# A change to a kernel

A Trainium2 kernel in raw Bass. Each change is traced through the code before it is run; then its result is given, and at the end why.

## The inputs

The reference program's inputs, by name, type and shape:

~~~text
x: float32 [3125, 256]
src: int32 [50000]
dst: int32 [50000]
edge_weight: float32 [50000]
L0_gnn_W_self: float32 [3, 256, 256]
L0_gnn_W_neigh: float32 [3, 256, 256]
L0_gnn_bias: float32 [3, 256]
L0_ffn_Wg: float32 [256, 8]
L0_ffn_bg: float32 [8]
L0_ffn_bias: float32 [8]
L0_ffn_W1: float32 [8, 256, 512]
L0_ffn_b1: float32 [8, 512]
L0_ffn_W2: float32 [8, 512, 256]
L0_ffn_b2: float32 [8, 256]
L1_gnn_W1: float32 [256, 256]
L1_gnn_b1: float32 [256]
L1_gnn_W2: float32 [512, 256]
L1_gnn_b2: float32 [256]
L1_gnn_Wl: float32 [512, 256]
L1_gnn_bl: float32 [256]
L1_gnn_root_idx: int32 [128]
L1_ffn_router_w1: float32 [256, 128]
L1_ffn_router_b1: float32 [128]
L1_ffn_router_w2: float32 [128, 6]
L1_ffn_router_b2: float32 [6]
L1_ffn_expert_w1: float32 [6, 256, 256]
L1_ffn_expert_b1: float32 [6, 256]
L1_ffn_expert_w2: float32 [6, 256, 256]
L1_ffn_expert_b2: float32 [6, 256]
L1_ffn_expert_w3: float32 [6, 256, 256]
L1_ffn_expert_b3: float32 [6, 256]
L2_gnn_W: float32 [256, 256]
L2_gnn_att_src: float32 [1, 4, 64]
L2_gnn_att_dst: float32 [1, 4, 64]
L2_gnn_bias: float32 [256]
L2_ffn_router_w: float32 [32, 256]
L2_ffn_router_b: float32 [32]
L2_ffn_W1: float32 [32, 256, 64]
L2_ffn_b1: float32 [32, 64]
L2_ffn_W2: float32 [32, 64, 256]
L2_ffn_b2: float32 [32, 256]
L3_gnn_theta_w: float32 [256, 256]
L3_gnn_theta_b: float32 [256]
L3_gnn_phi_w: float32 [256, 256]
L3_gnn_phi_b: float32 [256]
L3_ffn_sW1: float32 [256, 256]
L3_ffn_sb1: float32 [256]
L3_ffn_sW2: float32 [256, 128]
L3_ffn_sb2: float32 [128]
L3_ffn_sW3: float32 [128, 256]
L3_ffn_sb3: float32 [256]
L3_ffn_eW1: float32 [4, 256, 128]
L3_ffn_eb1: float32 [4, 128]
L3_ffn_eW2: float32 [4, 128, 64]
L3_ffn_eb2: float32 [4, 64]
L3_ffn_eW3: float32 [4, 64, 256]
L3_ffn_eb3: float32 [4, 256]
L3_ffn_gW: float32 [256, 4]
L3_ffn_gb: float32 [4]
~~~

## The kernel

This version passes the check below. Parts that the changes do not touch are left out, as marked.

~~~python
import concourse.bass as bass
import numpy as np
from concourse import mybir
from contextlib import ExitStack
F32, I32, U32, U16, BF16 = mybir.dt.float32, mybir.dt.int32, mybir.dt.uint32, mybir.dt.uint16, mybir.dt.bfloat16
ALU = mybir.AluOpType
ACT = mybir.ActivationFunctionType
AX = mybir.AxisListType.X
N, E, D = 3125, 50000, 256
NB, BLOCKS = 125, 25
TE = 128
GT = 4
# ... lines 13 to 16 left out
RT = RG * GT
GW = 260
HEADS, HD = 4, 64
YW = GW + HEADS
# ... lines 21 to 30 left out
NO_EDGE = TILES * TE
# ... lines 32 to 40 left out
def clear(nc, signals):
    with nc.Block() as block:
        @block.gpsimd
        def _(pool):
            for s in signals.by_name.values():
# ... lines 46 to 57 stand in the diff
        rows = take(4 * wide).rearrange("p (n c j) -> p n c j", n=4, j=TE)
        nxt_f = cut(take(wide))
        bar = cut(take(wide // 2).bitcast(BF16))
# ... lines 61 to 71 stand in the diff
        coefficients = take(2 * STEP)[0:1].rearrange("p (n i) -> p n i", n=2)
        parts = take(2 * BLOCKS * STEP)[0:1].rearrange("p (n d i) -> p n d i", n=2, i=STEP)
        words = take(BLOCKS)[0:1]
# ... lines 75 to 81 stand in the diff
        chosen = take(4 * VISITS_SHOWN * GT).rearrange("p (c v) -> p c v", c=4)
        DST, SRC, WGT, LAST = range(4)
        def in_rows(eng, tile, dram, shift, signal):
            for c in range(3):
                at = shift + c * 128 * TE
                eng.dma_start(tile[:, c, :], dram[at:at + 128 * TE].rearrange("(p j) -> p j", j=TE)).then_inc(signal, 16)
            at = shift + 3 * 128 * TE
            full = (E - at) // TE
            eng.dma_start(tile[0:full, 3, :], dram[at:at + full * TE].rearrange("(p j) -> p j", j=TE)).then_inc(signal, 16)
            at += full * TE
            eng.dma_start(tile[full:full + 1, 3, 0:E - at], dram[at:E].rearrange("(p j) -> p j", p=1)).then_inc(signal, 16)
        block = ctx.enter_context(nc.Block())
        @block.gpsimd
        def _(pool):
            pool.memset(m.ident[:, :], 0.0).then_inc(S("ident0"), 1)
            pool.wait_ge(S("ident0"), 1)
            pool.affine_select(out=m.ident[:, :], in_=m.ident[:, :], compare_op=ALU.not_equal, fill=1.0, base=0,
                               pattern=[[-1, 128]], channel_multiplier=1).then_inc(S("ident"), 1)
            pool.iota(m.iota[:, :], pattern=[[1, 128]], base=0, channel_multiplier=0,
                      allow_small_or_imprecise_dtypes=True).then_inc(S("iota"), 1)
            pool.iota(m.nodes[:, :], pattern=[[NB, BLOCKS]], base=0, channel_multiplier=1,
                      allow_small_or_imprecise_dtypes=True).then_inc(S("nodes"), 1)
            pool.iota(lanes, pattern=[[128, 4]], base=0, channel_multiplier=1,
# ... lines 105 to 110 stand in the diff
            pool.affine_select(out=sp, in_=sp, compare_op=ALU.not_equal, fill=1.0, base=0,
# ... lines 112 to 117 stand in the diff
            in_rows(sp, src_i, a["src"], 0, S("src_in"))
            in_rows(sp, rows[:, WGT], a["edge_weight"], 0, S("wgt_in"))
            sp.wait_ge(S("src_16"), 2)
            for n in range(2):
                for c, full in enumerate([128, 128, 128, 8]):
                    at = c * 128 * TE
                    sp.dma_start(m.src_rows[n, at:at + full * TE].rearrange("(p j) -> p j", j=TE), src_16[0:full, n, c, :])\
# ... lines 125 to 128 left out
            sp.wait_ge(S("bar"), 2)
            sp.dma_start(m.bars[0:1].rearrange("(p j) -> p j", p=1), bar0[0:1, 0:1]).then_inc(S("bars_out"), 16)
            for c in range(3):
                at = 1 + c * 128 * TE
                sp.dma_start(m.bars[at:at + 128 * TE].rearrange("(p j) -> p j", j=TE), bar[:, c, :]).then_inc(S("bars_out"), 16)
# ... lines 134 to 139 stand in the diff
            nc.vector.memset(nxt_i[:, :, :], N - 1 - NOWHERE).then_inc(S("filled"), 1)
            nc.vector.memset(src_i[:, :, :], N - 1).then_inc(S("filled"), 1)
            nc.vector.memset(rows[:, WGT], 0.0).then_inc(S("filled"), 1)
            nc.vector.memset(empty, LOWEST).then_inc(S("empty"), 1)
# ... lines 144 to 146 left out
            nc.vector.memset(m.ones[:, :], 1.0).then_inc(S("ones"), 1)
            nc.vector.memset(m.eps[:, :], 1e-5).then_inc(S("ones"), 1)
            nc.vector.memset(m.turns[:, :], 1).then_inc(S("glo0"), 1)
            nc.vector.memset(m.fr[:, :], 0).then_inc(S("glo0"), 1)
            nc.vector.memset(one_row[:, :], 1.0).then_inc(S("glo0"), 1)
            for n, factors in enumerate([[1.0 - 4096.0] + [-4096.0 * 2 ** i for i in range(3)] + [4096.0 * 8],
# ... lines 153 to 158 stand in the diff
            nc.vector.tensor_scalar(nxt_f[:, :, :], nxt_i[:, :, :], -1.0, float(N - 1), ALU.mult, ALU.add).then_inc(S("nxt_f"), 1)
            dve.wait_ge(S("src_in"), 80)
            nc.vector.tensor_scalar(rows[:, SRC], src_i[:, :, :], -1.0, float(N - 1), ALU.mult, ALU.add).then_inc(S("src_f"), 1)
            dve.wait_ge(S("src_f"), 1)
# ... lines 163 to 165 left out
            nc.vector.tensor_scalar(src_hi[:, :, :], src_i[:, :, :], 7, None, ALU.arith_shift_right).then_inc(S("src_parts"), 1)
            dve.wait_ge(S("src_parts"), 2)
            nc.vector.tensor_copy(src_16[:, 0], src_lo[:, :, :]).then_inc(S("src_16"), 1)
            nc.vector.tensor_copy(src_16[:, 1], src_hi[:, :, :]).then_inc(S("src_16"), 1)
            dve.wait_ge(S("dst_f"), 1)
            dve.wait_ge(S("nxt_f"), 1)
# ... lines 172 to 193 stand in the diff
            c.link(nc.vector.tensor_tensor_scan(ready[:, :], begun[:, 1:25], begun[:, 1:25], float(STEP), ALU.max, ALU.max))
            c.link(nc.vector.scalar_tensor_tensor(ready[:, :], m.iota[0:1, 0:24], float(STEP), ready[:, :], ALU.mult, ALU.add))
            c.link(nc.vector.tensor_scalar(begun[:, 1:25], ready[:, :], float(STEP), None, ALU.add))
            c.link(nc.vector.tensor_scalar(begun[:, 0:1], need[:, 0:1], float(STEP), None, ALU.max))
# ... lines 198 to 201 left out
            c.link(nc.vector.tensor_scalar(after[:, 0:23], ready[:, 1:24], float(VISITS), 65536.0, ALU.min, ALU.mult))
            c.link(nc.vector.tensor_tensor(begun[:, 0:24], begun[:, 0:24], after[:, :], ALU.add))
            c.link(nc.vector.tensor_copy(turns[:, 0:24, 0], begun[:, 0:24]))
            c.link(nc.vector.tensor_copy(in_turn[:, OPENING], m.iota[0:1, 0:STEP]))
            c.link(nc.vector.tensor_tensor(in_turn[:, 0:24], ready[:, :].unsqueeze(2).to_broadcast([1, 24, STEP]),
# ... lines 207 to 218 stand in the diff
            dve.wait_ge(S("coefficients"), 2 * STEP)
            every = VISITS_MAX + BLOCKS * STEP
            nc.vector.tensor_scalar(over[0:25, 0:every], m.bank[6][0:25, 0:every], ends[0:25, 1:2], None, ALU.is_ge).then_inc(S("over"), 1)
            nc.vector.tensor_scalar(over[0:25, every:NUMBERS], m.bank[6][0:25, every:NUMBERS], ends[0:25, 0:1], None, ALU.is_ge)\
                .then_inc(S("over"), 1)
            dve.wait_ge(S("ended"), 1)
            c = Chain(dve, S("visit_steps"), 0, VISIT_ROWS + 3)
# ... lines 226 to 232 left out
            c.link(nc.vector.tensor_tensor(number[:, 0:every], number[:, 0:every], ended[:, 0:every], ALU.subtract))
            c.link(nc.vector.tensor_scalar(number[:, 0:every], number[:, 0:every], float(GROUPS - 1), None, ALU.min))
            c.link(nc.vector.scalar_tensor_tensor(by_tile(tile_row), of_visits(number), float(GT),
# ... lines 236 to 247 left out
            c = Chain(dve, S("word_steps"), 0, 8)
            c.link(nc.vector.tensor_tensor(late(parts[:, 1]), late(by_turn(number)), early(by_turn(number)), ALU.subtract))
# ... lines 250 to 259 left out
                dve.wait_ge(S("columns"), n + 1)
                nc.vector.tensor_copy(out[:, :], m.bank[bank][:, 0:TILES]).then_inc(S("columns_out"), 1)
            for n, (out, bank) in enumerate([(m.node_v, 1), (m.weight_v, 3)]):
                dve.wait_ge(S("columns_v"), n + 1)
# ... lines 264 to 277 stand in the diff
                    t = nc.tensor.transpose(m.bank[1 + n][:, c * 128:(c + 1) * 128], rows[:, n, c, :], m.ident[:, :])
                t.then_inc(S("columns"), 1)
            pe.wait_ge(S("numbers"), 1)
            nc.tensor.matmul(m.bank[6][0:25, 0:NUMBERS], one_row[:, 0:25], number, start=True, stop=True).then_inc(S("numbers_across"), 1)
            pe.wait_ge(S("over"), 2)
            nc.tensor.matmul(m.bank[7][0:1, 0:NUMBERS], m.ones[0:25, :], over[0:25, :], start=True, stop=True).then_inc(S("ended"), 1)
            pe.wait_ge(S("visit_steps"), VISIT_ROWS)
            nc.tensor.matmul(m.bank[0][:, 0:VISITS_SHOWN * GT], one_row, tile_row, start=True, stop=True).then_inc(S("tiles_across"), 1)
            for n, bank, signal, count in [(DST, 1, "dst_f", 1), (WGT, 3, "wgt_in", 80)]:
                pe.wait_ge(S(signal), count)
# ... lines 288 to 291 left out
                if n == DST:
# ... lines 293 to 295 left out
class Chain:
    def __init__(self, eng, signal, t, steps):
        self.eng, self.counter, self.t, self.steps, self.done = eng, signal, t, steps, 0
    def link(self, ins):
        self.done += 1
        ins.then_inc(self.counter, 1)
        self.eng.wait_ge(self.counter, self.t * self.steps + self.done)
    def end(self):
        assert self.done == self.steps, (self.done, self.steps)
def norm_stats(nc, m, S, dve, t, rows, name="norm"):
    c = Chain(dve, S(name + "_steps"), t, 2)
    dve.sem_inc(S("turn"), 1)
    c.link(nc.vector.bn_stats(m.st[:, :], rows))
    dve.sem_inc(S("turn"), 1)
    c.link(nc.vector.bn_aggr(m.mv[:, :], m.st[:, :]))
    c.end()
def norm_rows(nc, m, S, dve, t, rows, name="norm", to=None, free=()):
# ... lines 313 to 315 left out
    to = m.xn if to is None else to
    nc.vector.tensor_scalar(to[:, :], rows, m.mv[:, 0:1], m.rs[:, :], ALU.subtract, ALU.mult).then_inc(S(name + "_xn"), 1)
def norm_dve(nc, m, S, dve, t, rows, name="norm"):
    norm_stats(nc, m, S, dve, t, rows, name)
    norm_rows(nc, m, S, dve, t, rows, name)
def norm_act(nc, m, S, act, t, name="norm"):
    act.wait_ge(S(name + "_steps"), t * 2 + 2)
    nc.scalar.activation(m.ln[:, :], m.mv[:, 1:2], ACT.Ln, bias=m.eps[:, :]).then_inc(S(name + "_ln"), 1)
    act.wait_ge(S(name + "_ln"), t + 1)
    nc.scalar.activation(m.rs[:, :], m.ln[:, :], ACT.Exp, scale=-0.5).then_inc(S(name + "_rs"), 1)
def turn_pe(nc, m, S, pe, t, name="norm", of=None):
    xn = m.xn if of is None else of
    pe.wait_ge(S(name + "_xn"), t + 1)
    nc.tensor.transpose(m.bank[3][:, 0:NB], xn[:, 0:128], m.ident[0:NB, 0:NB])
    nc.tensor.transpose(m.bank[3][:, NB:2 * NB], xn[:, 128:256], m.ident[0:NB, 0:NB]).then_inc(S(name + "_turned"), 1)
def turn_act(nc, m, S, act, t, name="norm", to=None, primed=0):
    to = m.xt if to is None else to
    act.wait_ge(S(name + "_turned"), t + (1 + primed))
    nc.scalar.copy(to[:, :, :], m.bank[3][:, 0:2 * NB].rearrange("p (k n) -> p k n", k=2)).then_inc(S(name + "_xt"), 1)
def product(nc, out, xt, w, signal):
    k = w.shape[1]
    for j in range(k):
        last = nc.tensor.matmul(out, xt[:, j, :], w[:, j, :], start=(j == 0), stop=(j == k - 1))
    last.then_inc(signal, 1)
def first_store(act, m, S, signals=("stored",)):
    for i, signal in enumerate(signals):
        act.dma_start(m.primer[i:i + 1, 0:1], m.ident[0:1, 0:1]).then_inc(S(signal), 16)
def store_act(nc, m, S, act, t, psum, width, table, signal, per_block=1):
    act.wait_ge(S(signal), t + 1)
    act.wait_ge(S("stored"), t * 16 * per_block + 16)
    nc.scalar.copy(m.stage[:, 0:width], psum).then_inc(S("stage"), 1)
    act.wait_ge(S("stage"), t + 2)
    act.dma_start(table[bass.ds(t * NB, NB), :], m.stage[:, 0:width]).then_inc(S("stored"), 16)
def router_steps(experts, softmax, top):
    return 1 + (5 if softmax else 0) + (9 if top == 2 else 3) + (2 if experts < 8 else 0)
def router_start(nc, m, S, dve, t, logits, bias, experts, softmax, top, logits_read=None):
    c = Chain(dve, S("router_steps"), t, router_steps(experts, softmax, top))
    wide = max(experts, 8)
# ... lines 354 to 358 left out
    if logits_read:
        dve.sem_inc(S(logits_read), 1)
    if softmax:
        dve.sem_inc(S("turn"), 1)
# ... lines 363 to 365 left out
def router_pick(nc, m, S, dve, t, c, experts, softmax, top):
    wide, pick = max(experts, 8), m.lg
# ... lines 368 to 373 left out
    dve.sem_inc(S("turn"), 1)
    c.link(nc.vector.max(m.v8[:, :], pick[:, 0:wide]))
    dve.sem_inc(S("turn"), 1)
# ... lines 377 to 394 left out
    nc.vector.tensor_tensor(m.c[:, 0:experts], m.c1[:, 0:experts], m.c2[:, 0:experts], ALU.add).then_inc(S("weights"), 1)
# ... lines 396 to 400 left out
def router_exp(nc, m, S, act, t, experts):
    act.wait_ge(S("router_steps"), t * router_steps(experts, True, 2) + (2 if experts < 8 else 0) + 3)
    nc.scalar.activation(m.ex[:, 0:experts], m.lg[:, 0:experts], ACT.Exp, bias=m.neg[:, :]).then_inc(S("router_exp"), 1)
def router_exp2(nc, m, S, act, t, experts, softmax):
    act.wait_ge(S("router_steps"), t * router_steps(experts, softmax, 2) + (2 if experts < 8 else 0) + (10 if softmax else 5))
    nc.scalar.activation(m.e2[:, :], m.d12[:, :], ACT.Exp).then_inc(S("router_exp2"), 1)
def router_turned_act(nc, m, S, act, t, experts):
    act.wait_ge(S("weights_turned"), t + 1)
    nc.scalar.copy(m.ct[0:experts, :], m.bank[3][0:experts, 256:256 + NB]).then_inc(S("ct"), 1)
def router_pe(nc, m, S, pe, t, experts):
    pe.wait_ge(S("weights"), t + 1)
    nc.tensor.transpose(m.bank[3][0:experts, 256:256 + NB], m.c[:, 0:experts], m.ident[0:NB, 0:NB])\
        .then_inc(S("weights_turned"), 1)
class Loads:
    def __init__(self, pairs, ahead=False):
        self.pairs, self.count, self.flag = pairs, len(pairs), "loaded_ahead" if ahead else "loaded"
    def one(self, sp, S, n):
        out, in_ = self.pairs[n]
        sp.dma_start(out, in_, allow_slow_non_contiguous=True).then_inc(S(self.flag), 16)
    def __call__(self, sp, S):
        for n in range(self.count):
# ... lines 422 to 480 stand in the diff
        S = Signals(ctx, nc, name)
        row, turned = m.scratch[:, 0:D], m.scratch[:, D:D + 256].rearrange("p (k n) -> p k n", k=2)
        soft = m.scratch[:, 2 * D:3 * D]
        rows_before = m.root_count
# ... lines 485 to 487 left out
        def _(sp):
            loads(sp, S)
            sp.dma_start(m.root_in[:, :], root_idx[0:1].partition_broadcast(128)).then_inc(S("root_in"), 16)
            sp.wait_ge(S("loaded"), 16 * loads.count)
            sp.wait_ge(S("root_in"), 16)
        @block.vector
        def _(dve):
            dve.wait_ge(S("root_in"), 16)
            nc.vector.tensor_scalar(m.root_in[:, :], m.root_in[:, :], N - 1, None, ALU.min).then_inc(S("root_found"), 1)
            dve.wait_ge(S("root_found"), 1)
            nc.vector.tensor_scalar(m.root[:, :], m.root_in[:, :], -1.0, float(N - 1), ALU.mult, ALU.add).then_inc(S("root"), 1)
# ... lines 499 to 503 left out
            else:
                nc.vector.tensor_tensor(out, m.bank[6][0:NB, 0:D], bias, ALU.add).then_inc(S("out"), 1)
# ... lines 506 to 512 left out
        def _(act):
            act.wait_ge(S("turned"), 1)
            nc.scalar.copy(turned, m.bank[3][:, 0:256].rearrange("p (k n) -> p k n", k=2)).then_inc(S("turned_in"), 1)
        @block.tensor
        def _(pe):
            pe.wait_ge(S("soft"), 1)
            nc.tensor.transpose(m.bank[3][:, 0:128], soft[:, 0:128], m.ident[:, :])
            nc.tensor.transpose(m.bank[3][:, 128:256], soft[:, 128:256], m.ident[:, :]).then_inc(S("turned"), 1)
            pe.wait_ge(S("turned_in"), 1)
            pe.wait_ge(S("loaded"), 16 * loads.count)
# ... lines 523 to 526 left out
def loaded(eng, S, loads):
    eng.wait_ge(S(loads.flag), 16 * loads.count)
def table_act(nc, m, S, act, t, table, rows, signal, ahead=0, stored="stored"):
    act.wait_ge(S(signal), t + (1 + ahead))
    act.dma_start(table[bass.ds(t * NB, NB), :], rows).then_inc(S(stored), 16)
def attention_weights(nc, m, logit_table, expert_loads):
    ctx = ExitStack()
    with ctx:
        S = Signals(ctx, nc, "attweights")
        rows, small, turned = Arena(m.rows, RT * GW), Arena(m.sel_flat, 4 * GT * NB), Arena(m.ht_flat, 4 * 4 * NB)
        take = small.take
        wide = GT * TE
# ... lines 539 to 543 left out
        table, rest = take(100), take(100)
# ... lines 545 to 549 left out
        counts, upto, before, total = (take(BLOCKS)[0:NB] for _ in range(4))
# ... lines 551 to 576 left out
        own = heads_at(m.own[0:NB, 0:BLOCKS * 2 * HEADS])
# ... lines 578 to 586 left out
        def _(pool):
            pool.iota(lane_i, pattern=[[0, 1]], base=0, channel_multiplier=1).then_inc(S("lane"), 1)
            pool.wait_ge(S("slots"), 1)
            for h in range(HEADS):
                for d in range(BLOCKS):
                    pool.indirect_dma_start(out=m.firsts, out_offset=bass.IndirectOffsetOnAxis(ap=slot_i[:, h, d:d + 1], axis=0),
                                            in_=own[:, d, 0, h:h + 1], in_offset=None).then_inc(S("scattered"), 16)
        @block.sync
        def _(sp):
            sp.wait_ge(S("table0"), 1)
            sp.dma_start(table[:, 0:96].rearrange("p (t h) -> p t h", h=HEADS),
                         logit_table[0:24 * 128, :].rearrange("(t p) h -> p t h", p=128)).then_inc(S("table"), 16)
            sp.dma_start(table[0:N - 24 * 128, 96:100], logit_table[24 * 128:N, :]).then_inc(S("table"), 16)
# ... lines 600 to 622 left out
        def _(dve):
            nc.vector.memset(table, 0.0).then_inc(S("table0"), 1)
# ... lines 625 to 627 left out
            nc.vector.tensor_scalar(until, m.iota[0:NB, 0:NB], m.nodes[:, 0:1], None, ALU.is_ge).then_inc(S("counted"), 1)
# ... lines 629 to 653 left out
            nc.vector.tensor_scalar(m.ends[:, :], upto, float(NO_EDGE), None, ALU.add).then_inc(S("slots"), 1)
# ... lines 655 to 664 left out
            dve.wait_ge(S("table"), 32)
# ... lines 666 to 831 left out
class Experts:
    def __init__(self, count, layers, out, out_chunks):
        self.count, self.layers, self.out, self.out_chunks = count, layers, out, out_chunks
# ... lines 835 to 876 left out
    def act(self, nc, m, S, act, t, jobs):
        n = len(self.hidden)
        for (e, layer), i in self.hidden.items():
# ... lines 880 to 882 left out
            _, c_out, _, bias = self.layers[layer]
# ... lines 884 to 899 left out
def flow_pass(nc, m, name, table, kind, first, tile, last, weighted=False, sp_loads=(), in_between=None, stores={}, dve_first=None, dve_ready=None,
              primes=(), sums=None, accs=None):
    ctx = ExitStack()
    with ctx:
        S = Signals(ctx, nc, name)
# ... lines 905 to 907 left out
        arrived, before = m.arrived, m.arrived_count
# ... lines 909 to 948 left out
                    pool.sem_inc(S("turn"), 1)
# ... lines 950 to 952 left out
                        pool.sem_inc(S("turn"), 1)
# ... lines 954 to 1151 left out
def sage_pass(nc, m, name, table, next_table, w_table, w_self, bias, degrees, sums, loads=None):
    z = lambda t: sums[:, bass.ds(t * YW, GW)]
    of_y = lambda t: m.y[:, bass.ds(t * YW, D)]
    def close_dve(dve, S, t):
        if degrees:
            c = Chain(dve, S("degree_steps"), t, 5)
            at, count = bass.ds(t, 1), z(t)[:, D:D + 1]
# ... lines 1159 to 1177 left out
        nc.vector.tensor_tensor(of_y(t), m.bank[7][0:NB, 0:D], bias, ALU.add).then_inc(S("done"), 1)
# ... lines 1179 to 1217 left out
def conv_pass(nc, m, a, table, next_table, conv_table, w2, b1, ahead_loads):
    own = Loads([(w2, chunks(a["L1_gnn_W2"][0:D])), (b1, across(a["L1_gnn_b1"]))])
# ... lines 1220 to 1228 left out
        nc.vector.tensor_tensor(m.stage[:, 0:D], m.bank[6][0:NB, 0:D], m.root_out[0:NB], ALU.add).then_inc(S("table_rows"), 1)
    def close_act(act, S, t):
        table_act(nc, m, S, act, t, conv_table, m.h[:, :], "sums", stored="stored_sums")
        turn_act(nc, m, S, act, t, primed=1)
# ... lines 1233 to 1279 left out
    held, take, vec = Memory(), m.weights.take, m.vectors.take
    m.weights.reset()
    m.vectors.reset(keep=keep_vectors)
# ... lines 1283 to 1299 left out
def sage_experts_pass(nc, m, held, table, next_table, norm_table):
    w1, w2, wg, b1, b2, bg, bg2, rb, w_next = held.tiles
    loads = held.late
    experts = Experts(8, [(2, 4, lambda e, k, c: w1[:, e, k, c * 128:(c + 1) * 128], lambda e, c: b1[:, e, c:c + 1])],
                      lambda e, k: w2[e][:, k, :], 4)
    side, table_bank = m.bank[5], m.bank[4][0:NB, 0:D]
    logits, turned_weights = side[0:NB, 0:8], side[0:8, 256:256 + NB]
    of_x = lambda t: m.x[:, bass.ds(t * D, D)]
    def enter_dve(dve, S, t):
        rows = of_x(t)
# ... lines 1310 to 1313 left out
        norm_rows(nc, m, S, dve, t, of_x(t), free=[("norm_turned", t + 1)])
# ... lines 1315 to 1338 left out
        turn_act(nc, m, S, act, 0, primed=1)
# ... lines 1340 to 1440 left out
    held, take, vec = Memory(), m.weights.take, m.vectors.take
    m.weights.reset(keep=keep)
    m.vectors.reset(keep=keep_vectors)
# ... lines 1444 to 1467 left out
def conv_experts_pass(nc, m, held, table, next_table, logit_table):
# ... lines 1469 to 1472 left out
    side, table_bank = m.bank[5], m.bank[4]
    conv_rows, router_hidden, logits = side[0:NB, 0:D], side[:, 256:256 + NB], side[0:NB, 384:390]
    of_x = lambda t: m.x[:, bass.ds(t * D, D)]
# ... lines 1476 to 1481 left out
        rows = of_x(t)
# ... lines 1483 to 1490 left out
        norm_rows(nc, m, S, dve, t, of_x(t), free=[("conv_turned", t + 2)])
# ... lines 1492 to 1544 left out
        turn_act(nc, m, S, act, 0, primed=1)
# ... lines 1546 to 1662 left out
    held, take, vec = Memory(), m.weights.take, m.vectors.take
# ... lines 1664 to 1683 left out
def attention_experts_pass(nc, m, held, table, next_table):
    w1, w2, wr, theta, phi, gat_b, tb, pb, rb, b1, b2 = held.tiles
    m.weights.reset(keep=held.used)
    diff = m.weights.take(2 * D).rearrange("p (k f) -> p k f", k=2)
    heads = lambda ap: ap.rearrange("p (h f) -> p h f", h=HEADS)
    wide = lambda ap: ap.unsqueeze(2).to_broadcast([NB, HEADS, HD])
    hidden_bank, mask_bank = [m.bank[1], m.bank[2]], [m.bank[4], m.bank[5]]
    logits, turned_weights = m.bank[3][0:NB, 384:416], m.bank[3][0:32, 256:256 + NB]
    of_x = lambda t: m.x[:, bass.ds(t * D, D)]
# ... lines 1693 to 1707 left out
        rows, sums = of_x(t), with_ones(m.y[:, bass.ds(t * YW, GW)])
# ... lines 1709 to 1724 left out
        norm_rows(nc, m, S, dve, t, of_x(t), free=[("norm_turned", t + 1)])
# ... lines 1726 to 1743 left out
        rows = of_x(t)
# ... lines 1745 to 1752 left out
        nc.vector.tensor_tensor(of_y(t), m.bank[7][0:NB, D:2 * D], m.h[:, :], ALU.add).then_inc(S("own_kept"), 1)
# ... lines 1754 to 1777 left out
        turn_act(nc, m, S, act, 0, primed=1)
# ... lines 1779 to 1821 left out
    def act_block(act, S, d, beside, close, more):
        def relu(b):
            act.wait_ge(S("hidden_sums"), d * 4 + b + 1)
            for c in range(4):
                ins = nc.scalar.activation(m.ht[:, b, c, :], hidden_bank[b % 2][:, c * NB:(c + 1) * NB], ACT.Relu,
                                           bias=b1[:, 4 * b + c:4 * b + c + 1])
# ... lines 1828 to 1925 left out
def segment_tops(nc, m, table, closing):
    ctx = ExitStack()
    with ctx:
        S = Signals(ctx, nc, "tops")
        closing_loads, last_biases = closing.early, closing.tiles[-2]
        m.weights.reset(keep=closing.used[0])
        take = m.weights.take
# ... lines 1933 to 1938 left out
        stored = [S(f"stored_{k}") for k in range(2)]
# ... lines 1940 to 1960 left out
                pool.sem_inc(S("turn"), 1)
# ... lines 1962 to 2021 left out
        def _(pe):
            pe.sem_inc(S("turned"), 2 * RG)
# ... lines 2024 to 2028 left out
            def turn(i, j):
                k = j % RG
                pe.wait_ge(rows_in[k], i * 128 + (64 * (j // RG) + 64))
                pe.wait_ge(S("scanned"), i * (2 * SWEEP) + (2 * j + 2))
                for h in range(2):
                    for s in range(GT):
                        ins = nc.tensor.transpose(m.bank[2 * (j % 2) + h][:, s * TE:(s + 1) * TE],
                                                  tile(k, s)[:, h * 128:(h + 1) * 128], m.ident[:, :])
                    ins.then_inc(S("turned"), 1)
# ... lines 2038 to 2056 left out
    held, take, vec = Memory(), m.weights.take, m.vectors.take
# ... lines 2058 to 2082 left out
def closing_experts(nc, m, held, out):
    ctx = ExitStack()
    with ctx:
        S = Signals(ctx, nc, "closing")
        take = m.weights.take
        m.weights.reset(keep=held.used[0])
        s1, s2, s3, e1, e2, e3, wg, sb1, sb2, eb1, eb2, b3, gb = held.tiles
        W = 4
        xt = [take(2 * W * NB).rearrange("p (k n) -> p k n", k=2) for _ in range(2)]
# ... lines 2092 to 2097 left out
        st = take(W * 6)[0:NB].rearrange("p (t f) -> p t f", t=W)
        mv = take(W * 2)[0:NB].rearrange("p (t f) -> p t f", t=W)
        small = lambda: take(W)[0:NB]
        ln, rs, top, top2, sums, inverse, first, gap, gap_exp, w1, w2 = (small() for _ in range(11))
# ... lines 2102 to 2104 left out
        xn = [take(W * D)[0:NB].rearrange("p (t f) -> p t f", t=W) for _ in range(2)]
        batches = [(d, min(W, BLOCKS - d)) for d in range(0, BLOCKS, W)]
        gathered = lambda d, n: m.rows[0:NB, d * GW:(d + n) * GW].rearrange("p (t w) -> p t w", w=GW)[:, :, 0:D]
        of_x = lambda d, n: m.x[:, d * D:(d + n) * D].rearrange("p (t f) -> p t f", f=D)
# ... lines 2109 to 2134 left out
        def _(dve):
# ... lines 2136 to 2140 left out
            def entry(b):
# ... lines 2142 to 2160 left out
                ins.then_inc(S("xn"), 1)
            def router(b):
# ... lines 2163 to 2165 left out
                wide = lambda v: v[:, 0:n].unsqueeze(2).to_broadcast([NB, n, 4])
# ... lines 2167 to 2192 left out
                nc.vector.tensor_tensor(cw[:, 0:n, 0:4], cut(part1), cut(part2), ALU.add).then_inc(S("weights"), 1)
# ... lines 2194 to 2215 left out
        def _(act):
            def deviation(b):
                n = batches[b][1]
                act.wait_ge(S("entry_steps"), ENTRY * b + 4)
                nc.scalar.activation(ln[:, 0:n], mv[:, 0:n, 1], ACT.Ln, bias=m.eps[:, :]).then_inc(S("ln"), 1)
                act.wait_ge(S("ln"), b + 1)
                nc.scalar.activation(rs[:, 0:n], ln[:, 0:n], ACT.Exp, scale=-0.5).then_inc(S("rs"), 1)
            def turned(b):
                n = batches[b][1]
                for k in range(2):
                    act.wait_ge(S("turned"), 2 * b + k + 1)
                    nc.scalar.copy(xt[b % 2][:, k, 0:n * NB], m.bank[k][:, 0:n * NB]).then_inc(S("xt"), 1)
            def hidden(b, job):
                w = batches[b][1] * NB
                act.wait_ge(S("hidden_sums"), HIDDEN * b + job + 1)
                if job < 2:
                    to, bias = hs[:, job, 0:w], sb1[:, job:job + 1]
                elif job < 6:
                    to, bias = h1[:, job - 2, 0:w], eb1[:, job - 2:job - 1]
                elif job == 6:
                    to, bias = hs[:, 2, 0:w], sb2
                else:
                    to, bias = h2[:, job - 7, 0:w], eb2[:, job - 7:job - 6]
                nc.scalar.activation(to, bank_of(b, job)[:, 0:w], ACT.Relu, bias=bias).then_inc(S("hidden"), 1)
            deviation(0)
            turned(0)
            for b, (d, n) in enumerate(batches):
                act.wait_ge(S("router_steps"), ROUTER * b + 3)
                nc.scalar.activation(ex[:, 0:n], lg[:, 0:n], ACT.Exp).then_inc(S("gate_exp"), 1)
# ... lines 2245 to 2247 left out
                nc.scalar.activation(gap_exp[:, 0:n], gap[:, 0:n], ACT.Exp).then_inc(S("gap_exp"), 1)
# ... lines 2249 to 2253 left out
                nc.scalar.copy(ct[0:5, 0:n * NB], turned_w[0:5, 0:n * NB]).then_inc(S("ct"), 1)
# ... lines 2255 to 2261 left out
        def _(pe):
# ... lines 2263 to 2271 left out
            def turn(b, k):
                n = batches[b][1]
                if k == 0:
                    pe.wait_ge(S("xn"), b + 1)
                    if b:
                        pe.wait_ge(S("xt"), 2 * b)
                for t in range(n):
                    ins = nc.tensor.transpose(m.bank[k][:, t * NB:(t + 1) * NB], xn[b % 2][:, t, k * 128:(k + 1) * 128],
                                              m.ident[0:NB, 0:NB])
                ins.then_inc(S("turned"), 1)
            def gate(b, t):
                if t == 0:
                    pe.wait_ge(S("xt"), 2 * b + 2)
# ... lines 2285 to 2346 left out
class Arena:
    def __init__(self, tensor, size):
        self.tensor, self.size, self.used = tensor, size, 0
    def reset(self, keep=0):
        self.used = keep
    def take(self, columns):
        at, self.used = self.used, self.used + columns
        assert self.used <= self.size, (self.used, self.size)
        return self.tensor[:, at:at + columns]
def build(nc, a, out):
    m = Memory()
    ctx = ExitStack()
    with ctx:
# ... lines 2360 to 2368 left out
        m.rows = sb("rows", [128, RT * GW])
# ... lines 2370 to 2375 left out
        m.ident = sb("ident", [128, 128])
        m.iota = sb("iota", [128, 128])
        m.ones = sb("ones", [128, 1])
# ... lines 2379 to 2382 left out
        m.xn, m.h, m.h2 = small("xn h h2", [D, D, D])
        m.stage = sb("stage", [NB, GW])
        m.xt, m.xs = sb("xt", [128, 2, NB]), sb("xs", [128, 2, NB])
        m.xn2 = sb("xn2", [NB, D])
# ... lines 2387 to 2389 left out
        m.st, m.mv, m.ln, m.rs, m.eps = small("st mv ln rs eps", [6, 2, 1, 1, 1])
# ... lines 2391 to 2398 left out
        m.own = sb("own", [NB, (BLOCKS + 1) * 2 * HEADS])
        m.ends = sb("ends", [NB, BLOCKS], I32)
# ... lines 2401 to 2409 left out
        m.own_rows = m.scratch[0:NB, 2 * GT * YW + D:2 * GT * YW + D + GW]
# ... lines 2411 to 2414 left out
        m.weights = Arena(m.weights_t, 8 * 2 * 512 + 8 * 4 * D + 2 * D)
# ... lines 2416 to 2420 left out
        m.bank = [ctx.enter_context(nc.psum_tensor(f"bank{i}", [128, 512], F32)) for i in range(8)]
        m.acc = m.bank[0][0:NB, :]
        m.hid = [m.bank[1], m.bank[2]]
        m.src_rows = nc.dram_tensor("src_rows", (2, TILES * TE), U16).ap()
        m.firsts = nc.dram_tensor("first_slots", (4 * 65536 + N * HEADS, 1), F32).ap()
        m.bars = nc.dram_tensor("bars", (1 + TILES * TE,), BF16).ap()
        dram = lambda name, width: nc.dram_tensor(name, (N, width), F32).ap()
        tables = [dram(f"table_{i}", D) for i in range(6)]
        norm_table, conv_table, attention_table, logit_table = (
# ... lines 2430 to 2445 stand in the diff
        sage_pass(nc, m, "sage1", tables[1], tables[2], sage_w[:, 2], sage_w[:, 5], sage_b[:, 2], False, m.y, sage_experts.early)
        sage_experts_pass(nc, m, sage_experts, tables[2], tables[3], norm_table)
        m.weights.reset()
        m.vectors.reset(keep=m.root_vectors)
        w = m.weights.take(2 * D).rearrange("p (k f) -> p k f", k=2)
        root_row(nc, m, "root1", norm_table, a["L1_gnn_root_idx"], w, True, None, m.root_out[0:NB],
                 Loads([(w, chunks(a["L1_gnn_W2"][D:2 * D]))]))
        m.weights.reset()
        m.vectors.reset(keep=m.root_vectors)
# ... lines 2455 to 2457 left out
        conv_pass(nc, m, a, tables[3], tables[4], conv_table, w, b, conv_experts.early)
        m.weights.reset()
        m.vectors.reset(keep=m.root_vectors)
# ... lines 2461 to 2489 left out
~~~

## The check

Each version is built for the chip and then run in the instruction-level simulator with its race detector on. The run must end, and the outputs must be finite and agree with the reference within bounds. A version can fail by a data race, a semaphore race, a deadlock, NaN or inf, wrong values, a read of memory that it has not written, or a refusal by the build. The simulator fills memory that was never written with NaN and refuses most reads of bytes that still belong to an earlier tile. The race detector takes semaphore waits and drains, with what follows from them, as order. Queue order serves between TensorE's matmuls and transposes, except in the row-tile case below; on another engine it does not order a compute instruction's write after an earlier compute instruction's read, whatever the distance. It also counts as data races, when nothing orders them, two engines on one PSUM bank and 32-partition quadrant, reads included; two matmuls from different row tiles of one tiling mode into one bank and quadrant; and two Pool instructions in which different Q7 cores both read or both write the same 16 partitions, the cores being counted from each operand's start partition. A wait on an engine's compute instruction covers its earlier compute instructions. Most reads of SBUF or PSUM bytes last written under another tensor's name are refused, padding included.

## Change 1, to the kernel above

~~~diff
--- before.py
+++ after.py
@@ -46,12 +46,12 @@
                 pool.sem_clear(s)
 def chunks(ap, p=128):
     return ap.rearrange("(k p) m -> p k m", p=p)
-def edge_tables(nc, m, a):
+def edge_tables(nc, m, a, loads, held_columns):
     ctx = ExitStack()
     with ctx:
         S = Signals(ctx, nc, "edges")
         wide = 4 * TE
-        m.weights.reset()
+        m.weights.reset(keep=held_columns)
         take = m.weights.take
         cut = lambda ap: ap.rearrange("p (c j) -> p c j", j=TE)
         dst_i, nxt_i, src_i = (cut(take(wide).bitcast(I32)) for _ in range(3))
@@ -61,11 +61,10 @@
         src_hi, src_lo = (cut(take(wide).bitcast(I32)) for _ in range(2))
         src_16 = take(wide).bitcast(U16).rearrange("p (n c j) -> p n c j", n=2, j=TE)
         empty = take(4 * wide)
-        below = take(wide)
+        FULL = E // (GT * TE)
+        tail_i, tail_f = take(1).bitcast(I32)[0:FULL], take(1)[0:FULL]
+        starts_at, below = (take(24)[0:FULL] for _ in range(2))
         bar0 = take(1).bitcast(BF16)[0:1]
-        cnt = take(24)
-        ptr_i, glo_i = (take(24)[0:1].bitcast(I32) for _ in range(2))
-        glo_f = take(24)[0:1]
         NUMBERS = VISITS_MAX + BLOCKS * STEP + GROUPS
         VISIT_ROWS = 5
         need, begun = (take(BLOCKS)[0:1] for _ in range(2))
@@ -75,7 +74,7 @@
         ready = take(24)[0:1]
         number, ended = (take(NUMBERS)[0:1] for _ in range(2))
         over = take(NUMBERS)
-        ends, ends_i = take(2), take(1).bitcast(I32)
+        ends = take(2)
         one_row, after = take(128)[0:1], take(24)[0:1]
         lanes = take(4)
         tile_row, shift_row = (take(VISITS_SHOWN * GT)[0:1] for _ in range(2))
@@ -105,6 +104,8 @@
                       allow_small_or_imprecise_dtypes=True).then_inc(S("iota"), 1)
             pool.iota(number[:, 0:VISITS_MAX], pattern=[[1, VISITS_MAX]], base=0, channel_multiplier=0,
                       allow_small_or_imprecise_dtypes=True).then_inc(S("iota"), 1)
+            pool.iota(starts_at, pattern=[[NB, 24]], base=NB, channel_multiplier=0,
+                      allow_small_or_imprecise_dtypes=True).then_inc(S("starts_at"), 1)
             pool.memset(m.spread[:, :], 0.0).then_inc(S("spread0"), 1)
             pool.wait_ge(S("spread0"), 1)
             sp = m.spread[:, :].rearrange("e (f h) -> e f h", h=64)
@@ -112,6 +113,8 @@
                                pattern=[[-1, 32], [0, 64]], channel_multiplier=1).then_inc(S("iota"), 1)
         @block.sync
         def _(sp):
+            sp.dma_start(tail_i, a["dst"][0:FULL * GT * TE].rearrange("(g e) -> g e", e=GT * TE)[:, GT * TE - 1:GT * TE],
+                         allow_slow_non_contiguous=True).then_inc(S("tail_in"), 16)
             sp.wait_ge(S("filled"), 4)
             in_rows(sp, dst_i, a["dst"], 0, S("dst_in"))
             in_rows(sp, nxt_i, a["dst"], 1, S("nxt_in"))
@@ -134,6 +137,7 @@
             at = 1 + 3 * 128 * TE
             sp.dma_start(m.bars[at:at + 8 * TE].rearrange("(p j) -> p j", j=TE), bar[0:8, 3, :]).then_inc(S("bars_out"), 16)
             sp.wait_ge(S("bars_out"), 80)
+            loaded(sp, S, loads)
         @block.vector
         def _(dve):
             nc.vector.memset(dst_i[:, :, :], N - 1 - NOWHERE).then_inc(S("filled"), 1)
@@ -153,6 +157,11 @@
                                          [32.0] + [2.0 ** (20 + i) for i in range(4)]]):
                 for i, factor in enumerate(factors):
                     nc.vector.memset(coefficients[:, n, i:i + 1], factor).then_inc(S("coefficients"), 1)
+            dve.wait_ge(S("tail_in"), 16)
+            nc.vector.tensor_scalar(tail_f, tail_i, -1.0, float(N - 1), ALU.mult, ALU.add).then_inc(S("tail_f"), 1)
+            dve.wait_ge(S("tail_f"), 1)
+            dve.wait_ge(S("starts_at"), 1)
+            nc.vector.tensor_scalar(below, starts_at, tail_f, None, ALU.is_gt).then_inc(S("below"), 1)
             dve.wait_ge(S("dst_in"), 80)
             nc.vector.tensor_scalar(rows[:, DST], dst_i[:, :, :], -1.0, float(N - 1), ALU.mult, ALU.add).then_inc(S("dst_f"), 1)
             dve.wait_ge(S("nxt_in"), 80)
@@ -172,22 +181,11 @@
             nc.vector.tensor_tensor(rows[:, LAST], rows[:, DST], nxt_f[:, :, :], ALU.not_equal).then_inc(S("last_f"), 1)
             dve.wait_ge(S("last_f"), 1)
             nc.vector.tensor_scalar(bar[:, :, :], rows[:, LAST], LOWEST, None, ALU.mult).then_inc(S("bar"), 1)
-            for b in range(1, BLOCKS):
-                if b > 1:
-                    dve.wait_ge(S("cnt"), b - 1)
-                nc.vector.tensor_scalar(below[:, :], rows[:, DST].rearrange("p c j -> p (c j)"), float(NB * b), 0.0,
-                                        ALU.is_lt, ALU.add, accum_out=cnt[:, b - 1:b]).then_inc(S("cnt"), 1)
-            dve.wait_ge(S("ptr"), 1)
-            nc.vector.tensor_copy(ptr_i[:, :], m.bank[0][0:1, 0:24]).then_inc(S("ptr_i"), 1)
-            dve.wait_ge(S("ptr_i"), 1)
-            nc.vector.tensor_scalar(glo_i[:, :], ptr_i[:, :], 9, None, ALU.arith_shift_right).then_inc(S("glo_i"), 1)
-            dve.wait_ge(S("glo_i"), 1)
             dve.wait_ge(S("glo0"), 3)
-            nc.vector.tensor_copy(glo_f[:, :], glo_i[:, :]).then_inc(S("glo_f"), 1)
-            dve.wait_ge(S("glo_f"), 1)
             dve.wait_ge(S("iota"), 4)
+            dve.wait_ge(S("groups_done"), 1)
             c = Chain(dve, S("turn_steps"), 0, 15)
-            c.link(nc.vector.tensor_copy(need[:, 0:24], glo_f[:, :]))
+            c.link(nc.vector.tensor_copy(need[:, 0:24], m.bank[0][0:1, 0:24]))
             c.link(nc.vector.memset(need[:, 24:25], float(GROUPS - 1)))
             c.link(nc.vector.tensor_tensor(need[:, :], need[:, :], m.iota[0:1, 1:BLOCKS + 1], ALU.add))
             c.link(nc.vector.scalar_tensor_tensor(begun[:, 1:25], m.iota[0:1, 0:24], -float(STEP), need[:, 1:25], ALU.mult, ALU.add))
@@ -207,12 +205,10 @@
                                            m.iota[0:1, 0:STEP].unsqueeze(1).to_broadcast([1, 24, STEP]), ALU.add))
             c.end()
             nc.vector.tensor_copy(number[:, NUMBERS - GROUPS:NUMBERS], m.iota[0:1, 0:GROUPS]).then_inc(S("numbers"), 1)
-            c = Chain(dve, S("end_steps"), 0, 5)
+            c = Chain(dve, S("end_steps"), 0, 3)
             dve.wait_ge(S("ends_across"), 1)
-            c.link(nc.vector.tensor_copy(ends_i[0:24, :], m.bank[5][0:24, 0:1]))
-            c.link(nc.vector.tensor_scalar(ends_i[0:24, :], ends_i[0:24, :], 9, None, ALU.arith_shift_right))
             c.link(nc.vector.memset(ends[:, 0:1], float(GROUPS - 1)))
-            c.link(nc.vector.tensor_copy(ends[0:24, 0:1], ends_i[0:24, :]))
+            c.link(nc.vector.tensor_copy(ends[0:24, 0:1], m.bank[5][0:24, 0:1]))
             c.link(nc.vector.scalar_tensor_tensor(ends[0:25, 1:2], m.nodes[0:25, 0:1], 1.0, ends[0:25, 0:1], ALU.add, ALU.add))
             c.end()
             dve.wait_ge(S("numbers_across"), 1)
@@ -264,14 +260,15 @@
                 nc.vector.tensor_copy(out[:, :], m.bank[bank][:, 0:VISITS_SHOWN * GT]).then_inc(S("columns_out"), 1)
         @block.scalar
         def _(act):
+            loads(act, S)
             act.preload_act_table_set("natural_log_exp_and_others")
         @block.tensor
         def _(pe):
             pe.wait_ge(S("ident"), 1)
             pe.wait_ge(S("ones"), 2)
-            pe.wait_ge(S("cnt"), 24)
-            nc.tensor.matmul(m.bank[0][0:1, 0:24], m.ones[:, :], cnt[:, :], start=True, stop=True).then_inc(S("ptr"), 1)
-            nc.tensor.matmul(m.bank[5][0:24, 0:1], cnt[:, :], m.ones[:, :], start=True, stop=True).then_inc(S("ends_across"), 1)
+            pe.wait_ge(S("below"), 1)
+            nc.tensor.matmul(m.bank[0][0:1, 0:24], m.ones[0:FULL, :], below, start=True, stop=True).then_inc(S("groups_done"), 1)
+            nc.tensor.matmul(m.bank[5][0:24, 0:1], below, m.ones[0:FULL, :], start=True, stop=True).then_inc(S("ends_across"), 1)
             for n, signal, count in [(SRC, "src_f", 1), (LAST, "last_f", 1)]:
                 pe.wait_ge(S(signal), count)
                 for c in range(4):
@@ -422,59 +419,101 @@
             self.one(sp, S, n)
 def across(ap, p=NB):
     return ap.partition_broadcast(p)
-def first_block(nc, m, table, w_table, w_self, bias, loads):
+def first_block(nc, m, table, w_table, w_self, bias):
     ctx = ExitStack()
     with ctx:
         S = Signals(ctx, nc, "first")
+        take = m.weights.take
+        per_block = lambda width: take(BLOCKS * width)[0:NB].rearrange("p (t f) -> p t f", t=BLOCKS)
+        st, mv, ln, rs = per_block(6), per_block(2), per_block(1), per_block(1)
+        xn, xt, stage = [m.xn, m.xn2], [m.xt, m.xs], [m.stage, m.h]
+        turned_bank = [m.bank[2], m.bank[3]]
+        table_bank, own_bank = ([m.bank[n][0:NB, 0:D] for n in pair] for pair in ((4, 6), (5, 7)))
+        of_x = lambda t: m.x[:, t * D:(t + 1) * D]
         block = ctx.enter_context(nc.Block())
         @block.sync
         def _(sp):
-            loads(sp, S)
-            sp.wait_ge(S("loaded"), 16 * loads.count)
-            sp.sem_inc(S("weights_in"), 1)
-            sp.wait_ge(S("stored"), 16 * BLOCKS + 16)
+            for odd in range(2):
+                sp.wait_ge(S(f"stored_{odd}"), 16 * ((BLOCKS + 1 - odd) // 2))
         @block.vector
         def _(dve):
-            dve.wait_ge(S("weights_in"), 1)
-            norm_dve(nc, m, S, dve, 0, m.x[:, 0:D])
-            with dve.Fori(0, BLOCKS - 1) as t:
-                dve.wait_ge(S("norm_turned"), t + 1)
-                norm_dve(nc, m, S, dve, t + 1, m.x[:, bass.ds((t + 1) * D, D)])
-                own_part_dve(nc, m, S, dve, t, bias)
-            own_part_dve(nc, m, S, dve, BLOCKS - 1, bias)
+            def statistics(t):
+                nc.vector.bn_stats(st[:, t], of_x(t)).then_inc(S("statistics"), 1)
+                dve.wait_ge(S("statistics"), t + 1)
+                nc.vector.bn_aggr(mv[:, t], st[:, t]).then_inc(S("aggregated"), 1)
+            def rows(t):
+                dve.wait_ge(S("rs"), t + 1)
+                if t >= 2:
+                    dve.wait_ge(S("turned"), t - 1)
+                nc.vector.tensor_scalar(xn[t % 2][:, :], of_x(t), mv[:, t, 0:1], rs[:, t], ALU.subtract, ALU.mult).then_inc(S("xn"), 1)
+            def own(t):
+                dve.wait_ge(S("own_rows"), t + 1)
+                nc.vector.tensor_tensor(m.y[:, t * YW:t * YW + D], own_bank[t % 2], bias, ALU.add).then_inc(S("own_kept"), 1)
+            for t in range(3):
+                statistics(t)
+            for t in range(BLOCKS):
+                rows(t)
+                if t + 3 < BLOCKS:
+                    statistics(t + 3)
+                if t >= 2:
+                    own(t - 2)
+            own(BLOCKS - 2)
+            own(BLOCKS - 1)
         @block.scalar
         def _(act):
-            first_store(act, m, S)
-            norm_act(nc, m, S, act, 0)
-            turn_act(nc, m, S, act, 0)
-            with act.Fori(0, BLOCKS - 1) as t:
-                norm_act(nc, m, S, act, t + 1)
-                store_act(nc, m, S, act, t, m.bank[6][0:NB, 0:D], D, table, "table_rows")
-                act.wait_ge(S("own_rows"), t + 2)
-                turn_act(nc, m, S, act, t + 1)
-            store_act(nc, m, S, act, BLOCKS - 1, m.bank[6][0:NB, 0:D], D, table, "table_rows")
+            def deviation(t):
+                act.wait_ge(S("aggregated"), t + 1)
+                nc.scalar.activation(ln[:, t], mv[:, t, 1:2], ACT.Ln, bias=m.eps[:, :]).then_inc(S("ln"), 1)
+                act.wait_ge(S("ln"), t + 1)
+                nc.scalar.activation(rs[:, t], ln[:, t], ACT.Exp, scale=-0.5).then_inc(S("rs"), 1)
+            def turned(t):
+                act.wait_ge(S("turned"), t + 1)
+                if t >= 2:
+                    act.wait_ge(S("own_rows"), t - 1)
+                nc.scalar.copy(xt[t % 2][:, :, :], turned_bank[t % 2][:, 0:2 * NB].rearrange("p (k n) -> p k n", k=2)).then_inc(S("xt"), 1)
+            def store(t):
+                act.wait_ge(S("table_rows"), t + 1)
+                if t >= 2:
+                    act.wait_ge(S(f"stored_{t % 2}"), 16 * (t // 2))
+                nc.scalar.copy(stage[t % 2][:, 0:D], table_bank[t % 2]).then_inc(S("staged"), 1)
+                act.wait_ge(S("staged"), t + 1)
+                act.dma_start(table[t * NB:(t + 1) * NB, :], stage[t % 2][:, 0:D]).then_inc(S(f"stored_{t % 2}"), 16)
+            for t in range(2):
+                deviation(t)
+            for t in range(BLOCKS):
+                turned(t)
+                if t + 2 < BLOCKS:
+                    deviation(t + 2)
+                if t:
+                    store(t - 1)
+            store(BLOCKS - 1)
         @block.tensor
         def _(pe):
-            for name in ("stage", "done", "own_rows"):
-                pe.sem_inc(S(name), 1)
-            pe.wait_ge(S("weights_in"), 1)
-            turn_pe(nc, m, S, pe, 0)
-            with pe.Fori(0, BLOCKS - 1) as t:
-                pe.wait_ge(S("done"), t + 1)
-                table_and_own_pe(nc, m, S, pe, t, w_table, w_self)
-                pe.wait_ge(S("norm_xt"), t + 1)
-                turn_pe(nc, m, S, pe, t + 1)
-            pe.wait_ge(S("done"), BLOCKS)
-            table_and_own_pe(nc, m, S, pe, BLOCKS - 1, w_table, w_self)
+            def turn(t):
+                pe.wait_ge(S("xn"), t + 1)
+                if t >= 2:
+                    pe.wait_ge(S("xt"), t - 1)
+                for k in range(2):
+                    ins = nc.tensor.transpose(turned_bank[t % 2][:, k * NB:(k + 1) * NB], xn[t % 2][:, k * 128:(k + 1) * 128],
+                                              m.ident[0:NB, 0:NB])
+                ins.then_inc(S("turned"), 1)
+            def products(t):
+                pe.wait_ge(S("xt"), t + 1)
+                if t >= 2:
+                    pe.wait_ge(S("staged"), t - 1)
+                    pe.wait_ge(S("own_kept"), t - 1)
+                product(nc, table_bank[t % 2], xt[t % 2], w_table, S("table_rows"))
+                product(nc, own_bank[t % 2], xt[t % 2], w_self, S("own_rows"))
+            turn(0)
+            for t in range(BLOCKS):
+                if t + 1 < BLOCKS:
+                    turn(t + 1)
+                products(t)
     clear(nc, S)
 def table_and_own_pe(nc, m, S, pe, t, w_table, w_self):
     pe.wait_ge(S("norm_xt"), t + 1)
     product(nc, m.bank[6][0:NB, 0:D], m.xt, w_table, S("table_rows"))
     product(nc, m.bank[7][0:NB, 0:D], m.xt, w_self, S("own_rows"))
-def own_part_dve(nc, m, S, dve, t, bias):
-    dve.wait_ge(S("own_rows"), t + 2)
-    dve.wait_ge(S("stage"), t + 2)
-    nc.vector.tensor_tensor(m.y[:, bass.ds(t * YW, D)], m.bank[7][0:NB, 0:D], bias, ALU.add).then_inc(S("done"), 1)
 def root_row(nc, m, name, table, root_idx, w, leaky, bias, out, loads):
     ctx = ExitStack()
     with ctx:
@@ -2430,16 +2469,19 @@
             dram("norm_table", D), dram("conv_table", D), dram("attention_table", GW), dram("logit_table", HEADS))
         m.primer = dram("primer", 1)
         m.scanned = nc.dram_tensor("scanned", (TILES * TE + 1, D), F32).ap()
-        edge_tables(nc, m, a)
         m.weights.reset()
         m.vectors.reset()
         sage_w = m.weights.take(6 * 2 * D).rearrange("p (i k f) -> p i k f", i=6, k=2)
         sage_b = m.vectors.take(3 * D)[0:NB].rearrange("p (i f) -> p i f", i=3)
-        loads = Loads([(m.x[:, :].rearrange("p (t f) -> p t f", f=D), a["x"].rearrange("(t p) f -> p t f", p=NB))] +
+        loads = Loads([(m.x[:, t * D:(t + 5) * D].rearrange("p (t f) -> p t f", f=D), a["x"][t * NB:(t + 5) * NB].rearrange("(t p) f -> p t f", p=NB))
+                       for t in range(0, BLOCKS, 5)] +
                       [(sage_w[:, i], chunks(a["L0_gnn_W_neigh"][i])) for i in range(3)] +
                       [(sage_w[:, 3 + i], chunks(a["L0_gnn_W_self"][i])) for i in range(3)] +
                       [(sage_b[:, i], across(a["L0_gnn_bias"][i])) for i in range(3)])
-        first_block(nc, m, tables[0], sage_w[:, 0], sage_w[:, 3], sage_b[:, 0], loads)
+        edge_tables(nc, m, a, loads, 6 * 2 * D)
+        m.weights.reset(keep=6 * 2 * D)
+        first_block(nc, m, tables[0], sage_w[:, 0], sage_w[:, 3], sage_b[:, 0])
+        m.weights.reset(keep=6 * 2 * D)
         sage_pass(nc, m, "sage0", tables[0], tables[1], sage_w[:, 1], sage_w[:, 4], sage_b[:, 1], True,
                   m.weights.take(BLOCKS * YW)[0:NB])
         sage_experts = sage_expert_weights(m, a, 6 * 2 * D, 3 * D)
~~~

### Trace

1. Hunks in order.
- `edge_tables` gains `loads, held_columns` and its arena starts at `held_columns`.
- `cnt`, `ptr_i`, `glo_i`, `glo_f` and `ends_i` go. `tail_i`, `tail_f`, `starts_at` and a smaller `below` come.
- Pool gains an iota into `starts_at`. SP gains the `tail_i` DMA and a final `loaded` wait.
- DVE gains `tail_f` and `below`, and drops the 24 counts and the shift. `need` reads bank 0 directly. `end_steps` goes from 5 to 3 and reads bank 5.
- ACT issues `loads`. PE multiplies `below` into banks 0 and 5.
- `first_block` is rewritten as unrolled code with two slots per buffer, over banks 2 to 7. `own_part_dve` goes.
- `build` takes `sage_w` and `sage_b` first and splits the `x` load in five.

2. Arena space. `sage_w` takes 6*2*256 = 3072 columns; the arena holds 8192+8192+512 = 16896. The `edge_tables` takes, with `wide` = 512, are 1536+2048+512+256+1024+512+2048 = 7936. STEP is 5, from the five factors against the wait for `2 * STEP`. The next takes are 2+48+1+50+10+250+25+24 = 410, and then 2+128+24+4 = 158. NUMBERS fits one bank row, so at most 512, three times 1536. VISITS_SHOWN*GT also fits one bank, so six times that is at most 3072. The bound is 13112+3072 = 16184, under 16896 by 712 columns, or 2848 bytes per partition. The arena itself does not grow, so no SBUF total changes.

3. Do the early loads touch bytes in use? `sage_w` is columns 0 to 3071 and the scratch starts at 3072. `m.x` and `sage_b` have no printed use in `edge_tables`. Loads count: 5+3+3+3 = 14, all on ACT with flag "loaded". SP ends with `eng.wait_ge(S(loads.flag), 16 * loads.count)` = 224, the full total, so no partial count is trusted. The pieces t=0,5,...,20 cover 25 blocks and rows 0 to 3124.

4. Meaning of the new count. Before, ptr = edges with DST < 125b, and `>> 9` gave whole groups of 512. Now FULL = 50000//512 = 97, and `tail_i` row g is dst[512g+511]. `tail_f` = N-1-dst; `starts_at` is 125, 250, ..., 3000 for the 24 columns. `below` is 1 where 125b > tail. Is that the same number? ptr is used as a position, which needs DST ascending along the edges. Then group g lies fully below exactly when its last edge does, and the sum over g is floor(ptr/512). The partial 98th group never counted before, since ptr <= 50000 gives at most 97. The two agree.

5. Operands. `tail_f` is an fp32 [97,1] pointer scalar and `below` is [97,24]. Matmul one: `m.ones[0:FULL, :]` [97,1] against [97,24] gives [1,24] in bank 0. Matmul two gives [24,1] in bank 5. Contraction over exactly 97 written partitions leaves no unwritten row. The int32 to fp32 values stay below 2^24.

6. Order there. The DMA gives `tail_in` 16; DVE waits for 16, writes `tail_f`, waits on it, then waits for `starts_at`, then writes `below`. PE waits for `below`. `groups_done` is waited for before the `need` copy and `ends_across` before the `ends` links. Bank 0 is written again only after `visit_steps` reaches VISIT_ROWS, well behind the `need` copy on DVE. Nothing collides.

7. Could this block hang? Pool's new iota waits on nothing from DVE. SP issues the tail DMA before its `filled` wait, and DVE fills at its start. PE needs `below`, then `src_f` and `last_f`; DVE reaches `last_f` before it waits for `groups_done`. `iota` 4 is still met by m.iota, number, spread and the `lanes` iota, whose increment is cut off in print; the new iota has its own signal. `end_steps` has three links: memset, copy, sum. `turn_steps` swaps one link for one, so 15 stands.

8. Does a removed wait leave something bare? `cnt` let PE know that older DVE work was done. PE's later reads have `src_f`, `last_f`, `numbers`. The memset of `one_row` precedes `numbers` on DVE, and a wait covers earlier instructions. `ends` rows 24 up keep GROUPS-1 from the full memset, linked before the copy.

9. `first_block` scratch: 25*(6+2+1+1) = 250 columns after 3072, a slice per t, all written before read: bn_stats, wait `statistics` t+1, bn_aggr, `aggregated`, Ln, wait `ln`, Exp, `rs`. The wait also covers the same-engine read after write, which the Trainium skill's VectorE page says the drain does not make safe.

10. Slot reuse at t=2. `rows(2)` rewrites xn[0] after `turned` >= 1, the transposes of 0. `turn(2)` rewrites bank 2 after `xt` >= 1, the ACT copy of 0. `turned(2)` rewrites xt[0] after `own_rows` >= 1; the own product is issued after the table product, and the TensorE page has matmuls complete in program order, so both have read. `products(2)` rewrites banks 4 and 5 after `staged` >= 1 and `own_kept` >= 1. At t=13 the same four waits ask for 12, the events of trip 11. At t=24 they ask for 23, those of trip 22.

11. Bank sharing between engines: transposes 2/3, table 4/6, own 5/7. ACT reads 2, 3, 4, 6 and DVE reads 5, 7. While one of a pair is read PE writes the other, and step 10 guards the return. No bank has ACT and DVE together, which the PSUM page would make a collision.

12. Stage slots. `store(2)` waits `stored_0` >= 16, `store(3)` `stored_1` >= 16, `store(24)` `stored_0` >= 192, twelve earlier even stores. One DMA per semaphore is in flight. SP's end: 16*13 for even and 16*12 for odd, matching 13 and 12 stores. m.h is [NB, D], wide enough.

13. Can the pipeline lock? First trips: DVE does statistics 0,1,2, `rows(0)` on rs 1, statistics 3, `rows(1)` on rs 2. ACT runs deviation 0 and 1 first, so both come. PE: `turn(0)`, `turn(1)`, `products(0)` on xt 1, from `turned(0)`. ACT: deviation(2), `turned(1)`, deviation(3) on aggregated 4, `store(0)`. DVE: `rows(2)` on rs 3, statistics 5, `own(0)` on own_rows 1. PE: `turn(2)` on xn 3, and `products(1)`. Middle: `products(t)` needs `own(t-2)`, whose product is two trips back, and `turn(t+1)` needs `rows(t+1)`, which needs deviation(t+1) from ACT's trip t-1. Every need points backwards. The tail is `own(23)`, `own(24)`, `store(24)`, each fed by `products(23)` or `products(24)`.

14. Later users: `sage_pass` takes 6600 columns from 3072, the old offset. The primer's store is dropped; later passes call `first_store` in unseen lines, and only writes of the primer are printed. Any other caller of `own_part_dve` would be in left-out lines; no printed line calls it.

15. Weighing. No fault was met. The riskiest new access is the rewrite of xt[t%2] by ACT while PE may still multiply from it, closed by `act.wait_ge(S("own_rows"), t - 1)`. Next is the `below` count, which rests on the edge order of step 4. The forecast is a pass.

Verdict before the run: it passes the check (chance of passing: 88 in 100).

### Result

The version passed the check. It also gave the right result on a Trainium2 chip.

## Why change 1 passed

A near version failed with a semaphore race:

~~~text
SemaphoreRace: Activation (I-639) waits for semaphore $175 first_stored >= 16, which can be met by Activation (I-618) (incremented it to 16) and also by Activation (I-629) (incremented it to 32): on hardware the wait may pass after either.
~~~

From that version to this one:

~~~diff
--- before.py
+++ after.py
@@ -434,5 +434,6 @@
         @block.sync
         def _(sp):
-            sp.wait_ge(S("stored"), 16 * BLOCKS)
+            for odd in range(2):
+                sp.wait_ge(S(f"stored_{odd}"), 16 * ((BLOCKS + 1 - odd) // 2))
         @block.vector
         def _(dve):
@@ -474,8 +475,8 @@
                 act.wait_ge(S("table_rows"), t + 1)
                 if t >= 2:
-                    act.wait_ge(S("stored"), 16 * (t - 1))
+                    act.wait_ge(S(f"stored_{t % 2}"), 16 * (t // 2))
                 nc.scalar.copy(stage[t % 2][:, 0:D], table_bank[t % 2]).then_inc(S("staged"), 1)
                 act.wait_ge(S("staged"), t + 1)
-                act.dma_start(table[t * NB:(t + 1) * NB, :], stage[t % 2][:, 0:D]).then_inc(S("stored"), 16)
+                act.dma_start(table[t * NB:(t + 1) * NB, :], stage[t % 2][:, 0:D]).then_inc(S(f"stored_{t % 2}"), 16)
             for t in range(2):
                 deviation(t)
~~~

The weakest place is reuse of the two staging slots. `stage[t % 2]` may be overwritten only when the store from two trips back has landed, while the store of trip t-1 may still be in flight.

The line that keeps this right is `act.wait_ge(S(f"stored_{t % 2}"), 16 * (t // 2))`. Each parity has its own semaphore, and each store waits for all earlier stores of its parity. Store 2 needs `stored_0` at 16, which only store 0 can give; store 24 needs 192, from twelve even stores.

The near version put both parities on `stored` and waited for `16 * (t - 1)`. At t=2 that is 16, with stores 0 and 1 both issued. The message says I-639 waits for 16 and that I-618 or I-629 can meet it; these are likely the wait of store 2 and the DMAs of stores 0 and 1. The rule comes from the message and from the Trainium skill's DMA page: completion is not FIFO per issuing engine, and two DMAs in flight on one semaphore can fill each other's count. On a chip slot 0 could be overwritten while being read (not run).

SP's closing wait follows the split: 16*13 and 16*12.

The trace in hindsight. The forecast was right. Step 12 decided it: store 2 on `stored_0` >= 16, store 3 on `stored_1` >= 16, "One DMA per semaphore is in flight". That is the difference from the near version, though step 15 ranked the `xt` rewrite as riskiest.

Step 7 is false where it says of the `lanes` iota "whose increment is cut off in print": the diff's context prints it, `.then_inc(S("iota"), 1)`, directly before the iota into `number`. The four increments stand. Step 10 miscounts where it says "the same four waits": it has just named five, on `turned`, `xt`, `own_rows`, `staged` and `own_kept`; all five ask for 12 at t=13 and 23 at t=24, so its conclusion holds.

Step 4 rests on edges sorted so that DST ascends, which no printed line shows; the pass on the test's inputs supports it. Step 14 left other callers of `own_part_dve` and the later primer use to unseen lines; the pass settles both.

To carry over. When a store loop becomes double-buffered, check that no wait on a DMA semaphore can be met by the other slot's DMA still in flight; one semaphore per slot, waited for in full before its next DMA, keeps the count unambiguous.
